# First-layer start-up: the order of the weight and x loads, and the step at which the four engines prepare the weights

A Trainium2 kernel in raw Bass, reviewed for correctness before it was run.

## The reference

~~~python
import numpy as np
import jax
import jax.numpy as jnp
def _softmax(x, axis=-1):
    return jax.nn.softmax(x, axis=axis)
def _gelu(x):
    return jax.nn.gelu(x, approximate=True)
def _silu(x):
    return jax.nn.silu(x)
def _sigmoid(x):
    return jax.nn.sigmoid(x)
def _layernorm(x, axis=-1, eps=1e-05):
    m = jnp.mean(x, axis=axis, keepdims=True)
    v = jnp.var(x, axis=axis, keepdims=True)
    return (x - m) / jnp.sqrt(v + eps)
def _scatter_add(tgt, idx, src, axis=0):
    return tgt.at[idx].add(src)
def _segment_sum(src, seg, n):
    return jax.ops.segment_sum(src, seg, n)
kernel_name = 'mk_adj_resnorm_d2_adj_r2_5ca61c'
def setup_inputs(seed: int=0):
    np.random.seed(seed)
    _w = jnp.asarray
    def _rec_inputs():
        import jax
        import jax.numpy as jnp
        _gk = jax.random.key(seed)
        x = -0.0005207 + 1.001 * jax.random.normal(jax.random.fold_in(_gk, 1), (8192, 128), jnp.float32)
        _w = (1.0 + jnp.arange(8192, dtype=jnp.float32)) ** (-0.5)
        _w = _w / _w.mean()
        _pij = jnp.clip(0.00195312 * _w[:, None] * _w[None, :], 0.0, 1.0)
        _a = jax.random.uniform(jax.random.fold_in(_gk, 2), (8192, 8192)) < _pij
        _a = jnp.logical_or(_a, jnp.eye(8192, dtype=bool))
        _af = _a.astype(jnp.float32)
        _af = _af * jax.random.uniform(jax.random.fold_in(_gk, 3), (8192, 8192), jnp.float32, 0.05, 1)
        adj = _af
        return (x, adj)
    x, adj = _rec_inputs()
    def _L0_gnn_setup():
        import jax, jax.numpy as jnp
        import numpy as np
        ALPHA = 0.1
        N, F = (8192, 128)
        key = jax.random.key(seed)
        k1, k2, k3 = jax.random.split(key, 3)
        x = jax.random.normal(k1, (N, F), dtype=jnp.float32)
        adj = jax.random.uniform(k2, (N, N), dtype=jnp.float32)
        h = jax.random.normal(k3, (N, F), dtype=jnp.float32)
        return {'x': x, 'adj': adj, 'h': h}
    _L0_gnn_all = _L0_gnn_setup()
    _L0_gnn_in = {k: v for k, v in _L0_gnn_all.items() if k in ('h',)}
    del _L0_gnn_all
    def _L1_gnn_setup():
        import jax, jax.numpy as jnp
        import numpy as np
        N, DIN, DOUT = (4096, 128, 128)
        NEG = -9000000000000000.0
        ALPHA = 0.2
        key = jax.random.key(seed)
        kx, ka, kw, ks, kr = jax.random.split(key, 5)
        X = jax.random.normal(kx, (N, DIN), dtype=jnp.float32)
        A = (jax.random.uniform(ka, (N, N)) < 0.01).astype(jnp.float32)
        A = A.at[jnp.arange(N), jnp.arange(N)].set(1.0)
        lim_w = float(np.sqrt(6.0 / (DIN + DOUT)))
        W = jax.random.uniform(kw, (DOUT, DIN), jnp.float32, -lim_w, lim_w)
        b = jnp.zeros((DOUT,), jnp.float32)
        lim_a = float(np.sqrt(6.0 / (DOUT + 1)))
        a_s = jax.random.uniform(ks, (DOUT, 1), jnp.float32, -lim_a, lim_a)
        a_r = jax.random.uniform(kr, (DOUT, 1), jnp.float32, -lim_a, lim_a)
        return {'X': X, 'A': A, 'W': W, 'b': b, 'a_s': a_s, 'a_r': a_r}
    _L1_gnn_all = _L1_gnn_setup()
    _L1_gnn_in = {k: v for k, v in _L1_gnn_all.items() if k in ('W', 'b', 'a_s', 'a_r')}
    del _L1_gnn_all
    return {'x': x, 'adj': adj, 'L0_gnn_h': _L0_gnn_in['h'], 'L1_gnn_W': _L1_gnn_in['W'], 'L1_gnn_b': _L1_gnn_in['b'], 'L1_gnn_a_s': _L1_gnn_in['a_s'], 'L1_gnn_a_r': _L1_gnn_in['a_r']}
def reference(x, adj, L0_gnn_h, L1_gnn_W, L1_gnn_b, L1_gnn_a_s, L1_gnn_a_r):
    import jax
    import jax.numpy as jnp
    def _L0_gnn_ref(x, adj, h):
        import jax, jax.numpy as jnp
        import numpy as np
        ALPHA = 0.1
        N, F = (8192, 128)
        return (1.0 - ALPHA) * (adj @ x) + ALPHA * h
    def _L1_gnn_ref(X, A, W, b, a_s, a_r):
        import jax, jax.numpy as jnp
        import numpy as np
        N, DIN, DOUT = (4096, 128, 128)
        NEG = -9000000000000000.0
        ALPHA = 0.2
        H = X @ W.T + b
        s = H @ a_s
        r = H @ a_r
        e = jax.nn.leaky_relu(A * s + A * r.T, negative_slope=ALPHA)
        masked = jnp.where(A > 0, e, NEG)
        att = jax.nn.softmax(masked, axis=1)
        H_out = att @ H
        return H_out
    x = _layernorm(x + _L0_gnn_ref(x, adj, L0_gnn_h), axis=-1)
    x = _layernorm(x + _L1_gnn_ref(x, adj, L1_gnn_W, L1_gnn_b, L1_gnn_a_s, L1_gnn_a_r), axis=-1)
    return x
_drawn_inputs = setup_inputs
def setup_inputs(seed=0):
    import zlib
    import numpy as np
    out = dict(_drawn_inputs(seed))
    spreads = {'L1_gnn_b': (0.0, 0.1)}
    factors = {}
    for name, (base, spread) in spreads.items():
        noise = np.random.default_rng([zlib.crc32(name.encode()), seed]).standard_normal(out[name].shape)
        drawn = base * np.exp(spread * noise) if base else spread * noise
        out[name] = jnp.asarray(drawn.astype(out[name].dtype))
    for name, factor in factors.items():
        out[name] = (out[name] * factor).astype(out[name].dtype)
    return out
~~~

## The kernel before

This version passed the check below.

Parts that the change does not touch are left out, as marked.

~~~python
from contextlib import ExitStack
import concourse.bass as bass
from concourse import mybir
P = 128
BANK = 512
ALU = mybir.AluOpType
ACT = mybir.ActivationFunctionType
F32 = mybir.dt.float32
F32R = mybir.dt.float32r
BF16 = mybir.dt.bfloat16
MIX = 0.1
SLOPE = 0.2
EPS = 1e-5
LEAST_SHIFT = 1.0
MASKED_BY = 2.0 ** 14
def gnn_kernel(nc, x, adj, h, W, b, a_s, a_r, out):
    N, F = x.shape
    D = W.shape[0]
    assert F == P and D == P and N % 4096 == 0
    NB = N // P
    SUB = BANK // P
    GROUPS = N // BANK
    JW = 512
    LOADS = N // JW
    BPL = JW // P
    RING = 4
    TB = 5
    TURN_BANKS = 4
    LAG = 4
    V_LOADS = 7 * LOADS // 16
    T_LOADS = LOADS - V_LOADS
    V_BLOCKS, T_BLOCKS = V_LOADS * BPL, T_LOADS * BPL
    kinds = ["V" if ((k + 1) * V_BLOCKS + NB // 2) // NB > (k * V_BLOCKS + NB // 2) // NB else "T" for k in range(NB)]
    nth = [kinds[:k].count(kinds[k]) for k in range(NB)]
    step_of = {kind: [k for k in range(NB) if kinds[k] == kind] for kind in "TV"}
    x_block = [nth[k] + (T_BLOCKS if kinds[k] == "V" else 0) for k in range(NB)]
    load_order = sorted(((kind, c) for kind, loads in (("T", T_LOADS), ("V", V_LOADS)) for c in range(loads)),
                        key=lambda load: step_of[load[0]][load[1] * BPL])
    VLEAD = 2
    XBEFORE = 5
    XPIECE = JW
    XBLOCKS = XPIECE // P
    XPIECES = N // XPIECE
    first_step = [min(k for k in range(NB) if x_block[k] // XBLOCKS == i) for i in range(XPIECES)]
    piece_order = sorted(range(XPIECES), key=lambda i: first_step[i])
    Q = 32
    assert GROUPS % 2 == 0
    TILES = NB
    TURNS = 4
    assert (TILES - 4) % TURNS == 0
    CW = N // 4
    CHUNKS = N // CW
    QB = 2 * BANK // P
    QPC = CW // (QB * P)
    QPT = CHUNKS * QPC
    EARLY = 2
    AHEAD = 2
    PLAIN = CHUNKS - 1
    SIGNED = PLAIN - 1
    SIGNS_AT, SQUARES_AT = QPC, 2 * QPC
    ROOT = MASKED_BY ** -0.5
    HC = D + 1
    scratch = nc.dram_tensor("x1_scratch", (N, F), F32, kind="Internal").ap()
# ... lines 64 to 72 left out
    with ExitStack() as ctx:
        def sem(name):
            return ctx.enter_context(nc.semaphore(name))
        def sb(name, shape, dt=F32, scope=ctx):
            return scope.enter_context(nc.sbuf_tensor(name, shape, dt))
        ps = ctx.enter_context(nc.psum_tensor("ps", [P, 8, BANK], F32))
        ident = sb("ident", [P, P])
        bias = sb("bias", [P, 1])
        att = sb("att", [P, 2])
        power = sb("power", [P, SUB])
        sr_cols = sb("sr_cols", [P, NB, 2])
        leak_cols = sb("leak_cols", [P, NB])
        r_wide = sb("r_wide", [P, N])
        ones_col = sb("ones_col", [P, 1])
        Haug = sb("Haug", [P, NB, HC])
        a_ring = sb("a_ring", [P, RING * SUB * JW])
        one = ones_col[:, 0:1]
        square_slot = a_ring[:, :].rearrange("p (s m w) -> p s m w", s=RING, m=BANK // Q)
        with ExitStack() as place:
# ... lines 92 to 96 left out
        x_raw = Haug[:, :, :].rearrange("p b c -> p (b c)")[:, 0:N]
        const_in = sem("const_in")
        x_in = [sem(f"x_in{i}") for i in range(XPIECES)]
        ident_done = sem("ident_done")
        const_done = sem("const_done")
        slot_in = [sem(f"slot_in{i}") for i in range(RING)]
        chunk_in = [sem(f"chunk_in{i}") for i in range(RING)]
        wt_turned = sem("wt_turned")
        bias_spread = sem("bias_spread")
        weights_done = sem("weights_done")
        xh_done = sem("xh_done")
        xl_done = sem("xl_done")
# ... lines 109 to 136 left out
        def wait(eng, s, value):
            if not isinstance(value, int) or value > 0:
                eng.wait_ge(s, value)
        def wait_apart(eng, *waits):
# ... lines 141 to 143 left out
            else:
                held = [(s, eng.to_reg(value)) for s, value in waits]
                eng.wait_ge(const_in, 64)
                for s, value in held:
                    eng.wait_ge(s, value)
        def chunk(c):
            return slice(c * CW, (c + 1) * CW)
        def leak(act, i, e, c):
            wait_apart(act, (p_turned, (i - 2) * QPT + (c + 1) * QPC))
            act.activation(t[e][:, chunk(c)], r_wide[:, chunk(c)], ACT.Identity, scale=SLOPE,
                           bias=leak_cols[:, bass.ds(i, 1)]).then_inc(leak_done, 1)
        def leaky(dve, i, e, c):
            dve.wait_ge(leak_done, i * CHUNKS + c + 1)
# ... lines 157 to 159 left out
        def logits(dve, i, e, c):
            so_far = [(logits_done, i * CHUNKS + c)] if c > 0 else []
            wait_apart(dve, (leaky_done, i * CHUNKS + c + 1), (chunk_in[c], 16 * (i + 1)), *so_far)
            dve.tensor_tensor_reduce(out=t[e][:, chunk(c)], in0=chunk_slot[:, c], in1=t[e][:, chunk(c)],
                                     scale=1.0, scalar=LEAST_SHIFT if c == 0 else high[:, e, c - 1:c],
                                     op0=ALU.mult, op1=ALU.max,
                                     accum_out=high[:, e, c:c + 1]).then_inc(logits_done, 1)
        L0 = ExitStack()
        with L0:
            Wn = sb("Wn", [P, F], F32, L0)
            ones = sb("ones", [P, P], F32, L0)
            WTa = sb("WTa", [P, D + 2], F32, L0)
            bias_rows = sb("bias_rows", [P, D + 2], F32, L0)
            bias_wide = sb("bias_wide", [P, D + 2], F32, L0)
            xl = sb("xl", [P, N], F32R, L0)
            ah = sb("ah", [P, TB, BANK], F32R, L0)
# ... lines 176 to 190 left out
            off0 = sb("off0", [P, SUB], F32, L0)
            PROD, M0, M1, M2 = range(TURN_BANKS, TURN_BANKS + 4)
            PER = SUB // 2
            heads_ps = ps[:, M0:M0 + 2, 0:PER * (D + 2)].rearrange("p b (a c) -> p b a c", a=PER)
            at = {name: k * NB // 64 for name, k in dict(
                move=2, mix=3, turn=5, add=7, stats=9, means=11, norm=16, x1t=20, x1tm=21, heads=24, headm=26,
                rturn=30, rmove=31).items()}
            def buf(k):
                return k % TB
            def slot_of(kind, c, odd):
                return (odd * (V_LOADS if kind == "V" else T_LOADS) + c) % 2 + (2 if kind == "V" else 0)
            def slot_loads(kind, c, g, odd):
                per_group = V_LOADS if kind == "V" else T_LOADS
                pairs = g // 2 if isinstance(g, int) else (g - odd) // 2
                return pairs * per_group + (odd * per_group + c) // 2 + 1
            def groups(eng, group):
                group(0, None, 0)
                with eng.Fori(0, GROUPS // 2 - 1) as u:
                    group(2 * u + 1, 2 * u, 1)
                    group(2 * u + 2, 2 * u + 1, 0)
                group(GROUPS - 1, GROUPS - 2, 1)
            block = L0.enter_context(nc.Block())
            @block.sync
            def _(sp):
                sp.dma_start(Wn[:, :], W).then_inc(const_in, 16)
                sp.dma_start(bias[:, :], b.rearrange("(d one) -> d one", one=1)).then_inc(const_in, 16)
                sp.dma_start(att[:, 0:1], a_s).then_inc(const_in, 16)
                sp.dma_start(att[:, 1:2], a_r).then_inc(const_in, 16)
                xv = x.rearrange("(b p) f -> p b f", p=P)
                def x_piece(i):
                    to = x_raw[:, i * XPIECE:(i + 1) * XPIECE].rearrange("p (b f) -> p b f", f=F)
                    if i * XBLOCKS < T_BLOCKS:
                        sp.dma_start(to, xv[:, i * XBLOCKS:(i + 1) * XBLOCKS, :]).then_inc(x_in[i], 16)
                    else:
                        for q in range(P // Q):
                            sp.dma_start(to[q * Q:(q + 1) * Q], x_squares[i, q]).then_inc(x_in[i], 16)
                def loads(g, before, odd):
                    met = []
                    for kind, c in load_order:
                        first = step_of[kind][c * BPL]
                        if isinstance(g, int) and g == 0:
                            for i in piece_order:
                                if i not in met and first_step[i] <= first + BPL:
                                    x_piece(i)
                                    met.append(i)
                        slot = slot_of(kind, c, odd)
                        if kind == "T":
                            wait(sp, turned, (g * T_LOADS + c - 1) * BPL)
                            sp.dma_start(load_slot[:, slot], adj_groups[g, :, :, c * JW:(c + 1) * JW])\
                                .then_inc(slot_in[slot], 16)
                        else:
                            wait(sp, v_turned, (g * V_LOADS + c - 1) * BPL)
                            for q in range(P // Q):
                                sp.dma_start(square_slot[q * Q:(q + 1) * Q, slot], adj_squares[g, T_LOADS + c, q])\
                                    .then_inc(slot_in[slot], 16)
                groups(sp, loads)
                for c in range(RING):
                    if c < 2:
                        sp.wait_ge(turned, (GROUPS * T_LOADS - 1 + c) * BPL)
                    else:
                        sp.wait_ge(v_turned, (GROUPS * V_LOADS - 1 + c - 2) * BPL)
                    sp.dma_start(chunk_slot[:, c], adj_tiles[0, :, c * CW:(c + 1) * CW]).then_inc(chunk_in[c], 16)
            @block.gpsimd
            def _(pool):
                pool.memset(ones[:, :], 1.0).then_inc(ident_done, 1)
                pool.wait_ge(ident_done, 1)
                pool.affine_select(out=ident[:, :], in_=ones[:, :], compare_op=ALU.is_equal, fill=0.0,
                                   base=0, pattern=[[-1, P]], channel_multiplier=1).then_inc(ident_done, 1)
                pool.memset(ones_col[:, :], 1.0)
                pool.memset(power[:, :], -0.5).then_inc(ident_done, 1)
                def rows_in(g):
                    wait(pool, xh_rows_used, g)
                    pool.dma_start(xg[:, :].rearrange("p (a f) -> p a f", a=SUB), x_groups[g]).then_inc(xg_in, 16)
                    pool.dma_start(hg[:, :].rearrange("p (a f) -> p a f", a=SUB), h_groups[g]).then_inc(hg_in, 16)
                def norm_and_store(g):
                    wait_apart(pool, (stats_done, g + 1))
                    pool.tensor_scalar(ve0[:, :], mv0[:, :, 1], EPS, None, ALU.add).then_inc(gpow, 1)
                    pool.wait_ge(gpow, 3 * g + 1)
                    pool.tensor_tensor(rstd0[:, :], ve0[:, :], power[:, :], ALU.pow).then_inc(gpow, 1)
                    pool.wait_ge(gpow, 3 * g + 2)
                    pool.tensor_tensor(away0[:, :], mv0[:, :, 0], rstd0[:, :], ALU.mult).then_inc(gpow, 1)
                    wait_apart(pool, (gpow, 3 * g + 3))
                    pool.tensor_scalar(off0[:, :], away0[:, :], -1.0, None, ALU.mult).then_inc(rstd_done, 1)
                    pool.wait_ge(x1_done, g + 1)
                    pool.dma_start(x1_groups[g], x1[:, :, :]).then_inc(x1_out, 16)
                pool.wait_ge(ident_done, 3)
                rows_in(0)
                with pool.Fori(1, GROUPS) as g:
                    rows_in(g)
                    norm_and_store(g - 1)
                norm_and_store(GROUPS - 1)
                pool.wait_ge(x1_out, 16 * GROUPS)
            @block.scalar
            def _(act):
                def x_hi(i):
                    act.wait_ge(x_in[i], 16 if i * XBLOCKS < T_BLOCKS else 16 * (P // Q))
                    cols = slice(i * XPIECE, (i + 1) * XPIECE)
                    act.copy(xh[:, cols], x_raw[:, cols]).then_inc(xh_done, 1)
                for i in piece_order[:2]:
                    x_hi(i)
                act.wait_ge(wt_turned, 1)
                act.copy(WTa[:, :], ps[:, M0, 0:D + 2]).then_inc(weights_done, 1)
                act.wait_ge(bias_spread, 1)
                act.copy(bias_wide[:, :], ps[:, M1, 0:D + 2]).then_inc(weights_done, 1)
                def hi(g, k):
                    last = k - TB if k >= TB else max(j for j in range(NB) if buf(j) == buf(k)) - NB
                    wait(act, multiplied, g * NB + last + 1)
                    if kinds[k] == "T":
                        act.wait_ge(turned, g * T_BLOCKS + nth[k] + 1)
                        act.copy(ah[:, buf(k)], ps[:, nth[k] % TURN_BANKS]).then_inc(hi_done, 1)
                    else:
                        act.wait_ge(v_turned, g * V_BLOCKS + nth[k] + 1)
                        act.copy(ah[:, buf(k)], vt[:, nth[k] % 2]).then_inc(hi_done, 1)
                def move(g):
                    act.wait_ge(multiplied, (g + 1) * NB)
                    wait(act, prod_turned, g)
                    act.mul(prod[:, :], ps[:, PROD], 1.0 - MIX).then_inc(prod_moved, 1)
                def norm(g):
                    act.wait_ge(rstd_done, g + 1)
                    wait(act, x1_out, 16 * g)
                    for a in range(SUB):
                        last = act.activation(x1[:, a, :], y0[:, a, :], ACT.Identity, scale=rstd0[:, a:a + 1],
                                              bias=off0[:, a:a + 1])
                    last.then_inc(x1_done, 1)
                def move_x1t(g):
                    act.wait_ge(x1_turned, g + 1)
                    act.copy(x1T[:, :], ps[:, M1]).then_inc(x1t_moved, 1)
                def move_r(g):
                    act.wait_ge(r_turned, g + 1)
                    act.copy(r_wide[:, bass.ds(g * BANK, BANK)], ps[:, M2]).then_inc(r_moved, 1)
                def group(g, before, odd):
                    for k in range(NB):
                        hi(g, k)
                        for i in piece_order[2:]:
                            if before is None and k == first_step[i] - XBEFORE:
                                x_hi(i)
                        if before is not None:
                            if k == at["move"]:
                                move(before)
                            if k == at["norm"]:
                                norm(before)
                            if k == at["x1tm"]:
                                move_x1t(before)
                            if k == at["rmove"]:
                                move_r(before)
                groups(act, group)
                move(GROUPS - 1)
                act.wait_ge(leak_cols_done, 1)
                act.wait_ge(r_moved, EARLY * CW // BANK)
                for c in range(EARLY):
                    leak(act, 0, 0, c)
                for stage in (norm, move_x1t, move_r):
                    stage(GROUPS - 1)
            @block.vector
            def _(dve):
                dve.wait_ge(const_in, 64)
                dve.wait_ge(ident_done, 3)
                dve.tensor_scalar(bias_rows[:, 0:D], ident[:, :], bias[:, 0:1], None, ALU.mult)
                dve.tensor_scalar(bias_rows[:, D:D + 2], att[:, :], bias[:, 0:1], None, ALU.mult)\
                    .then_inc(const_done, 1)
                def x_lo(i):
                    dve.wait_ge(xh_done, piece_order.index(i) + 1)
                    cols = slice(i * XPIECE, (i + 1) * XPIECE)
                    dve.tensor_tensor(xl[:, cols], x_raw[:, cols], xh[:, cols], ALU.subtract).then_inc(xl_done, 1)
                def turn_squares(g, k, odd):
                    c = nth[k] // BPL
                    slot = slot_of("V", c, odd)
                    if nth[k] % BPL == 0:
                        dve.wait_ge(slot_in[slot], 16 * (P // Q) * slot_loads("V", c, g, odd))
                    n = nth[k] - 2
                    wait(dve, lo_done, (g - (n < 0)) * NB + step_of["V"][n] + 1)
                    w = (nth[k] % BPL) * Q
                    dve.transpose(vt[:, nth[k] % 2].rearrange("p (m r) -> p m r", r=Q),
                                  square_slot[:, slot, :, w:w + Q]).then_inc(v_turned, 1)
                for i in piece_order[:2]:
                    x_lo(i)
                def lo(g, k):
                    dve.wait_ge(hi_done, g * NB + k + 1)
                    whole = ps[:, nth[k] % TURN_BANKS] if kinds[k] == "T" else vt[:, nth[k] % 2]
                    dve.tensor_tensor(al[:, buf(k)], whole, ah[:, buf(k)], ALU.subtract).then_inc(lo_done, 1)
                def mix(g):
                    dve.wait_ge(xg_in, 16 * (g + 1))
                    dve.wait_ge(hg_in, 16 * (g + 1))
                    dve.scalar_tensor_tensor(out=xhg[:, :], in0=hg[:, :], scalar=MIX, in1=xg[:, :],
                                             op0=ALU.mult, op1=ALU.add).then_inc(xh_rows_used, 1)
                def add(g):
                    dve.wait_ge(xh_rows_used, g + 1)
                    dve.wait_ge(prod_turned, g + 1)
                    dve.tensor_tensor(y0[:, :, :].rearrange("p a f -> p (a f)"), ps[:, M0], xhg[:, :], ALU.add)\
                        .then_inc(vchain, 1)
                def stats(g):
# ... lines 382 to 389 left out
                def move_heads(g):
                    dve.wait_ge(weights_done, 2)
                    dve.wait_ge(heads_done, g + 1)
                    for half in range(2):
                        dve.tensor_tensor(Haug[:, bass.ds(g * SUB + half * PER, PER), 0:D], heads_ps[:, half, :, 0:D],
                                          bias_wide[:, 0:D].unsqueeze(1).broadcast_to([P, PER, D]), ALU.add)
                        last = dve.tensor_tensor(sr[:, half * PER:(half + 1) * PER, :], heads_ps[:, half, :, D:D + 2],
                                                 bias_wide[:, D:D + 2].unsqueeze(1).broadcast_to([P, PER, 2]), ALU.add)
                    last.then_inc(heads_moved, 1)
                    dve.wait_ge(heads_moved, g + 1)
                    dve.tensor_copy(sr_cols[:, bass.ds(g * SUB, SUB), :], sr[:, :, :]).then_inc(cols_done, 1)
                def group(g, before, odd):
                    for k in range(VLEAD):
                        if kinds[k] == "V":
                            turn_squares(g, k, odd)
                    for k in range(NB):
                        if k + VLEAD < NB and kinds[k + VLEAD] == "V":
                            turn_squares(g, k + VLEAD, odd)
                        lo(g, k)
                        for i in piece_order[2:]:
                            if before is None and k == first_step[i] - XBEFORE:
                                x_lo(i)
                        if before is not None:
                            for name, stage in (("mix", mix), ("add", add), ("stats", stats), ("means", means),
                                                ("headm", move_heads)):
                                if k == at[name]:
                                    stage(before)
                    if before is None:
                        dve.wait_ge(xl_done, XPIECES)
                        dve.memset(Haug[:, :, D:HC], 1.0).then_inc(const_done, 1)
                groups(dve, group)
                dve.wait_ge(cols_done, GROUPS - 1)
                dve.tensor_scalar(leak_cols[:, 0:NB - SUB], sr_cols[:, 0:NB - SUB, 0], SLOPE, None, ALU.mult)\
                    .then_inc(leak_cols_done, 1)
                for stage in (mix, add, stats, means):
                    stage(GROUPS - 1)
                leaky(dve, 0, 0, 0)
                logits(dve, 0, 0, 0)
                leaky(dve, 0, 0, 1)
                move_heads(GROUPS - 1)
                logits(dve, 0, 0, 1)
                dve.wait_ge(cols_done, GROUPS)
                dve.tensor_scalar(leak_cols[:, NB - SUB:NB], sr_cols[:, NB - SUB:NB, 0], SLOPE, None, ALU.mult)
            @block.tensor
            def _(pe):
                pe.wait_ge(const_in, 64)
                pe.wait_ge(ident_done, 3)
                pe.transpose(ps[:, M0, 0:D], Wn[:, :], ident[:, :])
                pe.matmul(ps[:, M0, D:D + 2], Wn[:, :], att[:, :], start=True, stop=True).then_inc(wt_turned, 1)
                def spread_bias():
                    pe.wait_ge(const_done, 1)
                    pe.matmul(ps[:, M1, 0:D + 2], ones[:, :], bias_rows[:, :], start=True, stop=True)\
                        .then_inc(bias_spread, 1)
                def turn(g, k, odd):
                    c, n = nth[k] // BPL, nth[k] - TURN_BANKS
                    slot = slot_of("T", c, odd)
                    if nth[k] % BPL == 0:
                        pe.wait_ge(slot_in[slot], 16 * slot_loads("T", c, g, odd))
                    wait(pe, lo_done, (g - (n < 0)) * NB + step_of["T"][n] + 1)
                    for a in range(SUB):
                        j = (nth[k] % BPL) * P
                        last = pe.transpose(ps[:, nth[k] % TURN_BANKS, a * P:(a + 1) * P],
                                            load_slot[:, slot, a, j:j + P], ident[:, :])
                    last.then_inc(turned, 1)
                def multiply(g, k):
                    pe.wait_ge(lo_done, g * NB + k + 1)
                    if isinstance(g, int) and g == 0 and k in first_step:
                        pe.wait_ge(xl_done, piece_order.index(first_step.index(k)) + 1)
                    if k == 0:
                        wait(pe, prod_moved, g)
                    cols = slice(x_block[k] * P, (x_block[k] + 1) * P)
                    pe.matmul(ps[:, PROD], xh[:, cols], ah[:, buf(k)], start=(k == 0), stop=False)
                    pe.matmul(ps[:, PROD], xl[:, cols], ah[:, buf(k)], start=False, stop=False)
                    pe.matmul(ps[:, PROD], xh[:, cols], al[:, buf(k)], start=False, stop=(k == NB - 1))\
                        .then_inc(multiplied, 1)
                def turn_prod(g):
                    pe.wait_ge(prod_moved, g + 1)
                    wait(pe, heads_moved, g)
                    if isinstance(g, int) and g == 0:
                        pe.wait_ge(weights_done, 2)
                    for a in range(SUB):
                        last = pe.transpose(ps[:, M0, a * P:(a + 1) * P], prod[:, a * P:(a + 1) * P], ident[:, :])
                    last.then_inc(prod_turned, 1)
                def turn_x1(g):
                    pe.wait_ge(x1_done, g + 1)
                    for a in range(SUB):
                        last = pe.transpose(ps[:, M1, a * P:(a + 1) * P], x1[:, a, :], ident[:, :])
                    last.then_inc(x1_turned, 1)
                def heads(g):
                    pe.wait_ge(x1t_moved, g + 1)
                    pe.wait_ge(const_done, 2)
                    for a in range(SUB):
                        last = pe.matmul(heads_ps[:, a // PER, a % PER, :], x1T[:, a * P:(a + 1) * P], WTa[:, :],
                                         start=True, stop=True)
                    last.then_inc(heads_done, 1)
                def turn_r(g):
                    pe.wait_ge(heads_moved, g + 1)
                    wait(pe, r_moved, g)
                    for a in range(SUB):
                        last = pe.transpose(ps[:, M2, a * P:(a + 1) * P],
                                            sr[:, a, 1:2].broadcast_to([P, P]), ident[:, :])
                    last.then_inc(r_turned, 1)
                def group(g, before, odd):
                    for k in range(NB):
                        if kinds[k] == "T":
                            turn(g, k, odd)
                        if k >= LAG:
                            multiply(g, k - LAG)
                        elif before is not None:
                            multiply(before, NB - LAG + k)
                        if before is not None:
                            if k == at["turn"]:
                                turn_prod(before)
                            if k == at["x1t"]:
                                turn_x1(before)
                            if k == at["heads"]:
                                heads(before)
                            if k == at["rturn"]:
                                turn_r(before)
                        elif k == 0:
                            spread_bias()
                groups(pe, group)
                for k in range(NB - LAG, NB):
                    multiply(GROUPS - 1, k)
                for stage in (turn_prod, turn_x1, heads, turn_r):
                    stage(GROUPS - 1)
        edges_done = sem("edges_done")
        sign_done = sem("sign_done")
        signed_done = sem("signed_done")
        shift_done = sem("shift_done")
        col_done = sem("col_done")
        bias_done = sem("bias_done")
        plain_exp = sem("plain_exp")
        plain_done = sem("plain_done")
        exp_done = sem("exp_done")
        q_used = sem("q_used")
        x1r_in = [sem(f"x1r_in{i}") for i in range(2)]
        recip_done = sem("recip_done")
        res_done = sem("res_done")
# ... lines 529 to 535 left out
        with L1:
            t.append(sb("t1", [P, N], F32, L1))
            edge = [sb(f"edge{i}", [P, PLAIN * CW], BF16, L1) for i in range(2)]
            pt = sb("pt", [P, 2, QB * P], F32, L1)
# ... lines 540 to 549 left out
            rstd1 = sb("rstd1", [P, 2], F32, L1)
            quota_ps = ps[:, 0:4, :].rearrange("p (q b) n -> p q (b n)", q=2)
            OUT = 4
            block = L1.enter_context(nc.Block())
            def steps(eng, step):
# ... lines 555 to 559 left out
                for e in range(2):
                    step(TILES - 2 + e, e)
            def before(i, e):
                return i // 2 if isinstance(i, int) else (i - e) // 2
            def is_first(i):
                return isinstance(i, int) and i == 0
            def is_last(i):
                return isinstance(i, int) and i == TILES - 1
            @block.sync
            def _(sp):
                def load(i):
                    for c in range(CHUNKS):
                        if c == PLAIN:
                            sp.wait_ge(plain_done, i)
                        else:
                            read = sp.to_reg((i - 1) * CHUNKS + c + 1)
                            if c == SIGNED:
                                sp.wait_ge(sign_done, i)
                            if isinstance(i, int) and c < SIGNED:
                                sp.wait_ge(edges_done, c + 1)
                            sp.wait_ge(logits_done, read)
                        sp.dma_start(chunk_slot[:, c], adj_tiles[i, :, chunk(c)]).then_inc(chunk_in[c], 16)
                load(1)
                with sp.Fori(2, TILES) as i:
                    load(i)
            @block.gpsimd
            def _(pool):
# ... lines 587 to 590 left out
                def finish(i, e):
                    wait_apart(pool, (mv_done, i + 1))
                    pool.tensor_scalar(ve1[:, e:e + 1], mv1[:, e, 1:2], EPS, None, ALU.add).then_inc(eps_done, 1)
                    if not (isinstance(i, int) and i >= TILES - 2):
                        x1_in(i + 2, e)
                    pool.wait_ge(eps_done, i + 1)
                    pool.tensor_tensor(rstd1[:, e:e + 1], ve1[:, e:e + 1], power[:, 0:1], ALU.pow).then_inc(rs_done, 1)
                    wait_apart(pool, (rs_done, i + 1), (stored[e], 16 * before(i, e)))
                    pool.tensor_scalar(o1[:, e, :], y1[:, e, :], mv1[:, e, 0:1], rstd1[:, e:e + 1],
                                       ALU.subtract, ALU.mult).then_inc(normed, 1)
                    wait_apart(pool, (normed, i + 1))
                    pool.dma_start(out_tiles[i], o1[:, e, :]).then_inc(stored[e], 16)
# ... lines 603 to 606 left out
            def _(act):
                def probabilities(i, q):
                    act.wait_ge(p_turned, i * QPT + q + 1)
                    wait(act, q_used, i * QPT + q - 1)
                    if q // QPC == PLAIN:
                        act.copy(pt[:, q % 2], quota_ps[:, q % 2]).then_inc(exp_done, 1)
                    else:
                        act.activation(pt[:, q % 2], quota_ps[:, q % 2], ACT.Exp).then_inc(exp_done, 1)
# ... lines 615 to 618 left out
                def squares(i, e):
                    act.wait_ge(sign_done, i + 1)
                    act.activation(edge[e][:, chunk(SIGNED)], edge[e][:, chunk(SIGNED)], ACT.Square,
                                   scale=ROOT - 1.0, bias=one).then_inc(signed_done, 1)
                def plain(i, e):
                    act.wait_ge(bias_done, i + 1)
                    act.activation(t[e][:, chunk(PLAIN)], t[e][:, chunk(PLAIN)], ACT.Exp,
                                   bias=shift_bias[:, e:e + 1]).then_inc(plain_exp, 1)
                for c in range(EARLY, CHUNKS):
                    leak(act, 0, 0, c)
# ... lines 629 to 632 left out
                def step(i, e):
                    for c in range(CHUNKS):
                        for q in range(c * QPC, (c + 1) * QPC):
                            probabilities(i, q)
                            if q == 0:
                                plain(i, e)
                            if q == SIGNS_AT and not is_last(i):
                                signs(i + 1, 1 - e)
                            if q == SQUARES_AT and not is_last(i):
                                squares(i + 1, 1 - e)
                        if c + AHEAD < CHUNKS:
                            if not is_last(i):
                                leak(act, i + 1, 1 - e, c + AHEAD)
                        elif not (isinstance(i, int) and i >= TILES - 2):
                            leak(act, i + 2, e, c + AHEAD - CHUNKS)
                steps(act, step)
            @block.vector
            def _(dve):
# ... lines 651 to 655 left out
                def shifts(i, e):
                    dve.wait_ge(logits_done, (i + 1) * CHUNKS)
                    highest = high[:, e, CHUNKS - 1:CHUNKS]
                    dve.tensor_scalar(shift[:, e, :], ident[:, :], highest, -MASKED_BY, ALU.mult, ALU.mult)\
                        .then_inc(shift_done, 1)
                    dve.tensor_scalar(shift_col[:, e:e + 1], highest, -MASKED_BY, None, ALU.mult)\
                        .then_inc(col_done, 1)
                    dve.wait_ge(col_done, i + 1)
                    dve.tensor_scalar(shift_bias[:, e:e + 1], shift_col[:, e:e + 1], 1.0 / MASKED_BY, None,
                                      ALU.mult).then_inc(bias_done, 1)
                def mask(i, e):
                    dve.wait_ge(plain_exp, i + 1)
                    dve.scalar_tensor_tensor(out=t[e][:, chunk(PLAIN)], in0=chunk_slot[:, PLAIN], scalar=0.0,
                                             in1=t[e][:, chunk(PLAIN)], op0=ALU.is_gt, op1=ALU.mult)\
                        .then_inc(plain_done, 1)
                def denominators(i, e):
                    dve.wait_ge(q_used, (i + 1) * QPT)
                    dve.reciprocal(rden[:, e:e + 1], ps[:, OUT + e, D:D + 1]).then_inc(recip_done, 1)
                def residual(i, e):
                    dve.wait_ge(recip_done, i + 1)
                    dve.wait_ge(x1r_in[e], 16 * (before(i, e) + 1))
                    wait(dve, normed, i - 1)
                    dve.scalar_tensor_tensor(out=y1[:, e, :], in0=ps[:, OUT + e, 0:D], scalar=rden[:, e:e + 1],
                                             in1=x1r[:, e, :], op0=ALU.mult, op1=ALU.add).then_inc(res_done, 1)
                def statistics(i, e):
                    dve.wait_ge(res_done, i + 1)
# ... lines 682 to 761 left out
_INS = ['x', 'adj', 'L0_gnn_h', 'L1_gnn_W', 'L1_gnn_b', 'L1_gnn_a_s', 'L1_gnn_a_r']
def kernel(**inputs):
# ... lines 764 to 769 left out
    for name in _INS:
        a = _np.ascontiguousarray(inputs[name])
        arrays[f"in_{name}"] = a
        args.append(nc.dram_tensor(f"in_{name}", a.shape, _mybir.dt.from_np(a.dtype), kind="ExternalInput").ap())
    args.append(nc.dram_tensor("out_x", inputs["x"].shape, _mybir.dt.float32, kind="ExternalOutput").ap())
# ... lines 775 to 778 left out
~~~

## The change

The change lets the adjacency stream start sooner. The four small weight DMAs leave the head of the sync queue and go out after the third x piece, and each x piece is issued just before the adjacency load that first needs it. The preparation of `WTa` and `bias_wide`, which ran before group 0 but for PE's `spread_bias()` at its step 0, moves into group 0 around step `WEIGHTS_AT = NB // 4`. It is still ready well before group 1, where the heads first use it.

~~~diff
--- before.py
+++ after.py
@@ -208,16 +208,18 @@
                 with eng.Fori(0, GROUPS // 2 - 1) as u:
                     group(2 * u + 1, 2 * u, 1)
                     group(2 * u + 2, 2 * u + 1, 0)
                 group(GROUPS - 1, GROUPS - 2, 1)
+            WEIGHTS_AT = NB // 4
             block = L0.enter_context(nc.Block())
             @block.sync
             def _(sp):
-                sp.dma_start(Wn[:, :], W).then_inc(const_in, 16)
-                sp.dma_start(bias[:, :], b.rearrange("(d one) -> d one", one=1)).then_inc(const_in, 16)
-                sp.dma_start(att[:, 0:1], a_s).then_inc(const_in, 16)
-                sp.dma_start(att[:, 1:2], a_r).then_inc(const_in, 16)
                 xv = x.rearrange("(b p) f -> p b f", p=P)
+                def weights():
+                    sp.dma_start(Wn[:, :], W).then_inc(const_in, 16)
+                    sp.dma_start(bias[:, :], b.rearrange("(d one) -> d one", one=1)).then_inc(const_in, 16)
+                    sp.dma_start(att[:, 0:1], a_s).then_inc(const_in, 16)
+                    sp.dma_start(att[:, 1:2], a_r).then_inc(const_in, 16)
                 def x_piece(i):
                     to = x_raw[:, i * XPIECE:(i + 1) * XPIECE].rearrange("p (b f) -> p b f", f=F)
                     if i * XBLOCKS < T_BLOCKS:
                         sp.dma_start(to, xv[:, i * XBLOCKS:(i + 1) * XBLOCKS, :]).then_inc(x_in[i], 16)
@@ -229,11 +231,14 @@
                     for kind, c in load_order:
                         first = step_of[kind][c * BPL]
                         if isinstance(g, int) and g == 0:
                             for i in piece_order:
-                                if i not in met and first_step[i] <= first + BPL:
+                                if i not in met and first_step[i] <= first:
                                     x_piece(i)
                                     met.append(i)
+                            if len(met) == 3:
+                                weights()
+                                met.append("weights")
                         slot = slot_of(kind, c, odd)
                         if kind == "T":
                             wait(sp, turned, (g * T_LOADS + c - 1) * BPL)
                             sp.dma_start(load_slot[:, slot], adj_groups[g, :, :, c * JW:(c + 1) * JW])\
@@ -287,12 +292,13 @@
                     cols = slice(i * XPIECE, (i + 1) * XPIECE)
                     act.copy(xh[:, cols], x_raw[:, cols]).then_inc(xh_done, 1)
                 for i in piece_order[:2]:
                     x_hi(i)
-                act.wait_ge(wt_turned, 1)
-                act.copy(WTa[:, :], ps[:, M0, 0:D + 2]).then_inc(weights_done, 1)
-                act.wait_ge(bias_spread, 1)
-                act.copy(bias_wide[:, :], ps[:, M1, 0:D + 2]).then_inc(weights_done, 1)
+                def weights():
+                    act.wait_ge(wt_turned, 1)
+                    act.copy(WTa[:, :], ps[:, M0, 0:D + 2]).then_inc(weights_done, 1)
+                    act.wait_ge(bias_spread, 1)
+                    act.copy(bias_wide[:, :], ps[:, M1, 0:D + 2]).then_inc(weights_done, 1)
                 def hi(g, k):
                     last = k - TB if k >= TB else max(j for j in range(NB) if buf(j) == buf(k)) - NB
                     wait(act, multiplied, g * NB + last + 1)
                     if kinds[k] == "T":
@@ -323,8 +329,10 @@
                         hi(g, k)
                         for i in piece_order[2:]:
                             if before is None and k == first_step[i] - XBEFORE:
                                 x_hi(i)
+                        if before is None and k == WEIGHTS_AT + 1:
+                            weights()
                         if before is not None:
                             if k == at["move"]:
                                 move(before)
                             if k == at["norm"]:
@@ -342,13 +350,14 @@
                 for stage in (norm, move_x1t, move_r):
                     stage(GROUPS - 1)
             @block.vector
             def _(dve):
-                dve.wait_ge(const_in, 64)
-                dve.wait_ge(ident_done, 3)
-                dve.tensor_scalar(bias_rows[:, 0:D], ident[:, :], bias[:, 0:1], None, ALU.mult)
-                dve.tensor_scalar(bias_rows[:, D:D + 2], att[:, :], bias[:, 0:1], None, ALU.mult)\
-                    .then_inc(const_done, 1)
+                def weights():
+                    dve.wait_ge(const_in, 64)
+                    dve.wait_ge(ident_done, 3)
+                    dve.tensor_scalar(bias_rows[:, 0:D], ident[:, :], bias[:, 0:1], None, ALU.mult)
+                    dve.tensor_scalar(bias_rows[:, D:D + 2], att[:, :], bias[:, 0:1], None, ALU.mult)\
+                        .then_inc(const_done, 1)
                 def x_lo(i):
                     dve.wait_ge(xh_done, piece_order.index(i) + 1)
                     cols = slice(i * XPIECE, (i + 1) * XPIECE)
                     dve.tensor_tensor(xl[:, cols], x_raw[:, cols], xh[:, cols], ALU.subtract).then_inc(xl_done, 1)
@@ -408,8 +417,10 @@
                         lo(g, k)
                         for i in piece_order[2:]:
                             if before is None and k == first_step[i] - XBEFORE:
                                 x_lo(i)
+                        if before is None and k == WEIGHTS_AT - 1:
+                            weights()
                         if before is not None:
                             for name, stage in (("mix", mix), ("add", add), ("stats", stats), ("means", means),
                                                 ("headm", move_heads)):
                                 if k == at[name]:
@@ -431,13 +442,13 @@
                 dve.wait_ge(cols_done, GROUPS)
                 dve.tensor_scalar(leak_cols[:, NB - SUB:NB], sr_cols[:, NB - SUB:NB, 0], SLOPE, None, ALU.mult)
             @block.tensor
             def _(pe):
-                pe.wait_ge(const_in, 64)
                 pe.wait_ge(ident_done, 3)
-                pe.transpose(ps[:, M0, 0:D], Wn[:, :], ident[:, :])
-                pe.matmul(ps[:, M0, D:D + 2], Wn[:, :], att[:, :], start=True, stop=True).then_inc(wt_turned, 1)
-                def spread_bias():
+                def weights():
+                    pe.wait_ge(const_in, 64)
+                    pe.transpose(ps[:, M0, 0:D], Wn[:, :], ident[:, :])
+                    pe.matmul(ps[:, M0, D:D + 2], Wn[:, :], att[:, :], start=True, stop=True).then_inc(wt_turned, 1)
                     pe.wait_ge(const_done, 1)
                     pe.matmul(ps[:, M1, 0:D + 2], ones[:, :], bias_rows[:, :], start=True, stop=True)\
                         .then_inc(bias_spread, 1)
                 def turn(g, k, odd):
@@ -505,10 +516,10 @@
                             if k == at["heads"]:
                                 heads(before)
                             if k == at["rturn"]:
                                 turn_r(before)
-                        elif k == 0:
-                            spread_bias()
+                        elif k == WEIGHTS_AT:
+                            weights()
                 groups(pe, group)
                 for k in range(NB - LAG, NB):
                     multiply(GROUPS - 1, k)
                 for stage in (turn_prod, turn_x1, heads, turn_r):
~~~

## The check

The check is the build for the chip, then a run in the instruction-level simulator with its race detector on. The run must end, and the outputs must be finite and agree with the reference within bounds. The ways it can end:

A. it passes
B. a data race: two accesses to the same memory (SBUF, PSUM or DRAM) that nothing orders, a PSUM bank conflict among them
C. a semaphore race: a wait that different increments can meet, or an increment or clear that is not ordered with a wait and can change what the wait sees
D. deadlock or hang: instructions wait on each other for ever, whether the build finds the cycle, the simulator stops, or the run times out
E. NaN or inf turns up in an output or on the way
F. wrong values: finite, but they differ from the reference by more than the check allows
G. a read of memory that was never written or still holds another tile's data, or an access out of bounds
H. the build refuses the kernel: no space, an operand or instruction that the hardware rules do not allow, or a check of the builder such as low-precision accumulation
I. the chip stops the program with an error

## The review, before the run

Numbers: NB = 64, GROUPS = 16, T_LOADS = 9, V_LOADS = 7. V steps are k mod 16 in {1,3,5,7,10,12,14}. Load order with first steps: T0(0) V0(1) T1(8) V1(10) T2(15) V2(19) T3(22) V3(28) T4(29) T5(36) V4(37) T6(43) V5(46) T7(50) V6(55) T8(57).

**Are all x pieces and the weights issued, once each?** Piece i has the first step of its own load, so `first_step[i] <= first` issues exactly one piece before each load, 16 in all. `met` is [0], then [0, 9], then [0, 9, 1] before T1. There `len(met) == 3` fires and the appended marker makes it 4, so it cannot fire again. The block sits under `g == 0`. `const_in` gets 4 × 16 = 64, and every wait on it is for 64.

**Deadlock through later x pieces (least trusted place).** ACT stalls in `x_hi(i)` at k = first_step − 5, and SP must first pass the preceding loads.
- Pieces 1, 10 and 2: the loads before them (T0, V0, T1, V1) have no positive wait.
- Piece 11 (ACT k=14) follows T2, which needs `turned` 4, PE step 6.
- Piece 3 (k=17) follows V2, which needs `v_turned` 4, step 7.
- Piece 12 (k=23) follows T3: step 13. Piece 4 (k=24) follows V3: step 17.
- Piece 5 (k=31) follows T4: step 20. Piece 13 (k=32) follows T5: `turned` 16, step 27. This is the tightest.
- Pieces 6, 14, 7, 15, 8 (k=38, 41, 45, 50, 52) need steps 26, 34, 35, 41, 44.

PE at step 27 has needed `lo` up to 22, `xl_done` for pieces starting by 22 and, in `weights()`, `const_in` 64 and `const_done` 1, all available with ACT at 32. No cycle.

**Deadlock through the moved weights.**
- DVE at k=15 runs after `lo(0,15)`. That needs `hi(0,15)`, hence turn 15 and `multiplied` 11, which PE reaches at k=14.
- PE at k=16 does turn 16 and multiply 12 first, then waits for `const_in` 64 and `const_done` 1.
- ACT at k=17 needs `turned` 10 for `hi(0,16)`, and `multiplied` 13 for `hi(0,17)`. PE supplies both before its `weights()`.
- ACT then does `x_hi(3)` and waits on `wt_turned` and `bias_spread`.

The chain runs DVE 15 → PE 16 → ACT 17, with no edge back.

**PSUM M0 and M1.** In group 0 nothing else uses banks 5 and 6, since `turn_prod`, `turn_x1` and `heads` need a `before`. ACT reads M0 after `wt_turned` and M1 after `bias_spread`.

The `weights_done` wait in `turn_prod` is never emitted, because group 1 passes `2 * u`, not an int. The order still holds: `turn_prod(0)` waits for `prod_moved` 1, incremented by ACT's `move(0)`, later than the copies in ACT's stream. `turn_x1(0)` waits for `x1_done`, also from ACT. This was so before the change.

The new matmuls fall inside the open PROD accumulation. By the Trainium skill's PSUM page, a start flag clears written-bits only in its own bank and quadrants. PROD is bank 4, so its sum is untouched.

**Other consumers.** `heads` reads `WTa` after `x1t_moved`, later on ACT than the copies. `move_heads` waits for `weights_done` 2 before it reads `bias_wide`. `const_done` still goes to 1 in DVE `weights()` and to 2 at the Haug memset, in that order. PE keeps its early `ident_done` 3 wait for `turn`; in this layer DVE uses `ident` only in `weights()`, after its own wait.

**x_raw and Haug.** The memset still waits for `xl_done` 16, and each `x_lo` follows its `xh_done`, so no piece is in flight when Haug is written.

**wait_apart.** Its filler wait on `const_in` 64 is met by DMAs with nothing ahead of them that blocks; in this layer its use on Pool follows group 0.

**Numerics, shapes, space.** The same instructions run on the same operands, with no new buffers.

Chances: A 0.94, B 0.015, C 0.01, D 0.015, E 0.003, F 0.006, G 0.005, H 0.004, I 0.002.

Forecast: A.

## The result

The version passed the check.

## Which parts matter

Each of these was run through the same check:

- the change without its part at lines 215 to 236 (from `sp.dma_start(Wn[:, :], W).then_inc(const_in, 16)`) of the kernel before: passed the check
- the change without its part at lines 435 to 510 (from `pe.wait_ge(const_in, 64)`) of the kernel before: deadlocked ("DeadlockException: Deadlock detected! / simulate(): machine quiescent with 39 timeline(s) still parked — deadlock: /   core 0 I-2227: parked on SemWait { wait: SyncWait { sync_type: semaphore, id: 134, ant_name: Some("hi_done"), wait_mode: sem_ge_imm, wait_value: Some(3), wait_reg: None }, receive_overhead_ns: 7 }")

## Why

The change moves one dependency chain across three engines. DVE writes `bias_rows` and raises `const_done`. PE writes bank M0 and raises `wt_turned`, then waits for `const_done`, writes bank M1 and raises `bias_spread`. ACT copies both banks out. With `WEIGHTS_AT = NB // 4` = 16, group 0 places these at DVE k=15, PE k=16 and ACT k=17.

**What keeps the chain moving.** When DVE reaches `weights()` it has finished `lo(0, 15)`, so ACT has finished `hi(0, 15)`. That needs `multiplied` 11, which `multiply(0, 10)` gives at PE k=14. PE at k=16 first does its turn and `multiply(0, 12)`, and only then waits on `pe.wait_ge(const_done, 1)`. ACT's `hi(0, 17)` needs `multiplied` 13, which PE has already given. No edge points back.

**The run that shows why PE had to move.** Without the PE part, the old lines `elif k == 0:` and `spread_bias()` remain, and the simulator deadlocked.
- In code order, PE does `turn(0, 0)` and then stops in `spread_bias()` at k=0, waiting for `const_done` 1. `turned` is 1.
- ACT does `hi(0, 0)` and `hi(0, 1)`, the second from `vt`. It stops in `hi(0, 2)`, a T step that needs `turned` 2. `hi_done` is 2.
- DVE does `lo(0, 0)` and `lo(0, 1)`. It stops in `lo(0, 2)`, waiting for `hi_done` 3, which is the value in the message.
- DVE's `weights()` stands after `lo(0, 15)`, so DVE never raises `const_done`.

So DVE waits for ACT, ACT for PE, and PE for DVE.

**How far DVE could slip.** Moved to k=18, `weights()` would come after `lo(0, 18)`. That needs `hi(0, 18)`, which stands in ACT's stream after its wait on `bias_spread` at k=17, and which also needs `multiplied` 14, given at PE k=17. PE would still be held at k=16, so the same cycle would form. By count the place has two steps to spare (not run).

**DMA order.** `weights()` on SP goes out when `len(met) == 3`. Only the first loads stand before it, and their waits are not positive, so `const_in` reaches 64 without help from PE or DVE. The appended marker makes the length 4, so it happens once. Leaving out the whole SP part also passed. Correctness therefore does not need the new DMA order, and the moved preparation works with the loads at the head of the queue too.

**Later x pieces.** ACT can stall in `x_hi(i)` until SP gets past earlier loads. The tightest is piece 13, taken by ACT at k=32 behind a load that needs `turned` 16, which PE gives at step 27. ACT stalls only after `hi(0, 32)`, itself a T step that waits for the turn of step 32. The condition is met by then.

**PSUM banks.** In group 0 nothing else writes M0 or M1, because `turn_prod`, `turn_x1` and `heads` run only with a `before`. `turn_prod(0)` waits on `prod_moved`, which ACT raises in `move(0)`, after its copies. PROD is in another bank, so the new start flags leave its open sum alone. That follows the rule on the Trainium skill's PSUM page that a start flag clears written-bits only in the bank and quadrants it writes.

**Not settled.** The ACT and DVE parts were not left out alone (not run). By reading, the old ACT place before `hi(0, 0)` would hang on `wt_turned`, since PE could not reach k=16. The old DVE place would only raise `const_done` early. No timing is shown, so it is open whether the adjacency stream really starts sooner.

## On a chip

No chip run is shown, so the hoped-for earlier start is unmeasured. The waits on the chain are semaphores rather than timing, by the code, and M0 and M1 are handed from PE to ACT through `wt_turned` and `bias_spread`. That matters because the Trainium skill's PSUM page says a bank collision raises an error on the chip instead of stalling.

## The review in hindsight

The forecast was right. The deciding step was "The chain runs DVE 15 → PE 16 → ACT 17, with no edge back", backed by the counts for `multiplied` 11 and 13. The run with the PE part left out confirms that this was the place to count, since the PE wait left at k=0 closes a cycle.

The review gave its least trust to the later x pieces. Its figures there hold: step 27 against ACT k=32 is the smallest margin. It could have closed that place faster, because ACT finishing `hi(0, 32)` already proves PE is past step 27. Leaving out the SP part passed too, so neither order of the loads is needed for correctness.

One thing was left unsaid: the chain was shown to work as placed, but not how far it may move. The wait at `const_done` sits in the stream that feeds the engine which raises it, so DVE at k=18 would hang (not run). The bank and accumulation checks were sound.

## What to carry to other kernels

When one-time preparation moves from before a software pipeline to inside it, go through every engine's share together, and check that each wait stands late enough in its own stream for the engine that meets it to arrive. Count what the waiting engine has already given to the pipeline when it stops, because the engine it waits for may need more of that output first. Here one engine's wait left at step 0, with its producer at step 15, stopped PE, ACT and DVE by step 2.
